# Embedding lookup, pairwise interactions and a three-layer tower

A Trainium2 kernel in raw Bass, and a series of changes to it. Each change is traced through the code, then its result is given.

The kernel takes 512 samples with 27 embedding tables, fetching small tables by one-hot matmuls and the others by indirect DMA into `rows_sb` followed by tensor-engine transposes. The scalar engine writes both kinds into `embT`, whose padded feature slots feed the gram matmuls. The scalar and vector engines copy the diagonal blocks into `blocks`; the vector engine transposes these into `square` and packs the 351 pairs into `feats` beside the dense inputs. Three layers then run through the two banks of `mlp`. The scalar, vector and tensor engines walk one `SCHEDULE`, and counting semaphores guard every ring and bank.

## The inputs

The reference program's inputs, by name, type and shape:

~~~text
dense_ctx: float32 [512, 16]
ids: int32 [512, 27]
tbl_0: float32 [1250, 128]
tbl_1: float32 [1000, 128]
tbl_2: float32 [12500, 128]
tbl_3: float32 [1250, 128]
tbl_4: float32 [125000, 128]
tbl_5: float32 [1000, 128]
tbl_6: float32 [12500, 128]
tbl_7: float32 [1000, 128]
tbl_8: float32 [1000, 128]
tbl_9: float32 [1250, 128]
tbl_10: float32 [1000, 128]
tbl_11: float32 [12500, 128]
tbl_12: float32 [12500, 128]
tbl_13: float32 [12500, 128]
tbl_14: float32 [12500, 128]
tbl_15: float32 [1250, 128]
tbl_16: float32 [1000, 128]
tbl_17: float32 [1000, 128]
tbl_18: float32 [1250, 128]
tbl_19: float32 [12500, 128]
tbl_20: float32 [12500, 128]
tbl_21: float32 [1250, 128]
tbl_22: float32 [1250, 128]
tbl_23: float32 [1250, 128]
tbl_24: float32 [1250, 128]
tbl_25: float32 [1000, 128]
tbl_26: float32 [1250, 128]
W_top1: float32 [367, 512]
b_top1: float32 [512]
W_top2: float32 [512, 256]
b_top2: float32 [256]
W_top3: float32 [256, 1]
~~~

## The kernel

This version passes the check below.

~~~python
from contextlib import ExitStack
import concourse.bass as bass
import concourse.mybir as mybir
import numpy as np
FP32 = mybir.dt.float32
FP32R = mybir.dt.float32r
INT32 = mybir.dt.int32
ALU = mybir.AluOpType
ACT = mybir.ActivationFunctionType
P = 128
BATCH = 512
DIM = 128
ROWS = [1250, 1000, 12500, 1250, 125000, 1000, 12500, 1000, 1000, 1250, 1000, 12500, 12500, 12500,
        12500, 1250, 1000, 1000, 1250, 12500, 12500, 1250, 1250, 1250, 1250, 1000, 1250]
NF = len(ROWS)
DENSE = 16
H1, H2 = 512, 256
TILES = BATCH // P
CHUNK = 125
SELECTED = sorted(sorted(range(NF), key=lambda f: (ROWS[f], f))[:8], key=lambda f: (ROWS[f], f))
LOOKED_UP = [f for f in range(NF) if f not in SELECTED]
SLOTS = LOOKED_UP + SELECTED
NS, NL = len(SELECTED), len(LOOKED_UP)
CHUNKS = [ROWS[f] // CHUNK for f in SELECTED]
MAX_CHUNKS = max(CHUNKS)
FIRST_CHUNK = [sum(CHUNKS[:k]) for k in range(NS + 1)]
FIRST_ONEHOT = [FIRST_CHUNK[k] - k for k in range(NS + 1)]
CHUNK_OF = [FIRST_CHUNK[k] + c for k in range(NS) for c in range(CHUNKS[k] - 1)]
SIZES = sorted(set(CHUNKS))
PER_BANK = 4
LOOKUP_GROUPS = [list(range(g, min(g + PER_BANK, NL))) for g in range(0, NL, PER_BANK)]
NG = len(LOOKUP_GROUPS)
QUAD = 32
SIDE = P // QUAD
GROUPS = P // SIDE
STEP_GROUPS = 8
STEPS = GROUPS // STEP_GROUPS
WIDTH = 4
def pack_plan():
    copies, pairs = [], []
    blocks = range(1, NF, WIDTH)
    for b0 in blocks:
        rows = min(WIDTH, NF - b0)
        copies.append((b0 * QUAD, QUAD, rows, b0))
        pairs += [(a, b) for b in range(b0, b0 + rows) for a in range(b0)]
    for r in range(1, WIDTH):
        inner = [b0 for b0 in blocks if b0 + r < NF]
        copies.append(((1 + r) * QUAD + 1, WIDTH * (QUAD + 1), len(inner), r))
        pairs += [(b0 + x, b0 + r) for b0 in inner for x in range(r)]
    return copies, pairs
COPIES, PAIRS = pack_plan()
NPAIRS = NF * (NF - 1) // 2
FEATURES = NPAIRS + DENSE
K1 = -(-FEATURES // P)
K2, K3 = H1 // P, H2 // P
WRITTEN = [sum(count * width for _, _, count, width in COPIES[:n]) for n in range(len(COPIES) + 1)]
COPIES_OF = [min(n for n, w in enumerate(WRITTEN) if w >= min((k + 1) * P, NPAIRS)) for k in range(K1)]
ROOM = max(first + step * count for first, step, count, _ in COPIES)
WARM_UP = 10
LATE = 0
ONEHOT_RING = 10
TABLE_RING = 2
IDS_RING = 3
def feature_rows():
    at = []
    for a, b in PAIRS:
        i, j = sorted((SLOTS[a], SLOTS[b]))
        at.append(j * (j - 1) // 2 + i)
    return at + list(range(NPAIRS, FEATURES))
def schedule():
    lookups = [("transpose", t, g) for t in range(TILES) for g in range(NG)]
    order = []
    def add(*steps):
        for step in steps:
            if step[0] == "gram" and step[2] == 0:
                while lookups and lookups[0][1] <= step[1]:
                    order.append(lookups.pop(0))
            order.append(step)
    def add_lookups():
        order.append(lookups.pop(0))
    for k in range(NS):
        add(("select", k))
        if k >= LATE:
            add_lookups()
    for t in range(TILES):
        for c in range(STEPS):
            add(("gram", t, c))
            if lookups and lookups[0][1] <= t + 1:
                add_lookups()
            if t == TILES - 1:
                add(*[[("features", t - 1)], [("layer1", t - 1)], [], [("layer2", t - 1), ("layer3", t - 1)]][c])
            elif t:
                add(("features layer1 layer2 layer3".split()[c], t - 1))
    add(*[(stage, TILES - 1) for stage in ("features", "layer1", "layer2", "layer3")])
    return order
SCHEDULE = schedule()
def tower(nc, dense, ids, ids_rows, tables, w1, b1, w2, b2, w3, out):
    with ExitStack() as ctx:
        def sb(name, shape, dt=FP32):
            return ctx.enter_context(nc.sbuf_tensor(name, shape, dt))
        def ps(name, shape):
            return ctx.enter_context(nc.psum_tensor(name, shape, FP32))
        def sem(name):
            return ctx.enter_context(nc.semaphore(name))
        ids_sb = sb("ids_sb", [P, TILES, NF], INT32)
        rows_sb = sb("rows_sb", [P, TILES, NL, DIM])
        ids_all = sb("ids_all", [CHUNK, IDS_RING, BATCH], INT32)
        raw = sb("raw", [CHUNK, TABLE_RING, MAX_CHUNKS * DIM])
        hi = sb("hi", [CHUNK, TABLE_RING, MAX_CHUNKS * DIM], FP32R)
        lo = sb("lo", [CHUNK, TABLE_RING, MAX_CHUNKS * DIM], FP32R)
        onehot = sb("onehot", [CHUNK, ONEHOT_RING, BATCH], FP32R)
        onehot_last = sb("onehot_last", [CHUNK, 2, BATCH], FP32R)
        distance = sb("distance", [CHUNK, BATCH])
        number_i = sb("number_i", [CHUNK, 2, MAX_CHUNKS], INT32)
        number = sb("number", [CHUNK, 2, MAX_CHUNKS])
        minus_last = sb("minus_last", [CHUNK, 2])
        embT = sb("embT", [P, TILES, GROUPS, SIDE, QUAD])
        identity = sb("identity", [P, P])
        blocks = sb("blocks", [P, GROUPS, NF])
        square = sb("square", [P, ROOM])
        feats = sb("feats", [P, 2, K1 * P])
        featsT = sb("featsT", [P, K1 * P])
        h1T = sb("h1T", [P, K2 * P])
        h2T = sb("h2T", [P, K3 * P])
        y_sb = sb("y_sb", [1, BATCH])
        w1_sb = sb("w1_sb", [P, K1, H1])
        w2_sb = sb("w2_sb", [P, K2, H2])
        w3_sb = sb("w3_sb", [P, K3])
        b1_sb = sb("b1_sb", [P, K2])
        b2_sb = sb("b2_sb", [P, K3])
        rowsT = ps("rowsT", [P, 2, BATCH])
        gram = ps("gram", [P, 2, 2, BATCH])
        mlp = ps("mlp", [P, 2, BATCH])
        ids_in = sem("ids_in")
        gathered = [[sem(f"gathered_{t}_{g}") for g in range(NG)] for t in range(TILES)]
        table_in = [sem(f"table_in_{r}") for r in range(TABLE_RING)]
        ids_all_in = [sem(f"ids_all_in_{r}") for r in range(IDS_RING)]
        w_in = sem("w_in")
        dense_in = [sem(f"dense_in_{t}") for t in range(2)]
        out_done = sem("out_done")
        setup = sem("setup")
        number_done = sem("number_done")
        pad_done = sem("pad_done")
        hi_done = sem("hi_done")
        lo_done = sem("lo_done")
        negated = sem("negated")
        onehot_done = sem("onehot_done")
        distance_done = sem("distance_done")
        last_done = sem("last_done")
        chunk_used = sem("chunk_used")
        transposed = sem("transposed")
        lookups_read = sem("lookups_read")
        selected_read = sem("selected_read")
        gram_full = sem("gram_full")
        blocks_act = sem("blocks_act")
        blocks_dve = sem("blocks_dve")
        square_done = sem("square_done")
        packed = sem("packed")
        featsT_full = sem("featsT_full")
        featsT_done = sem("featsT_done")
        l1_full = sem("l1_full")
        h1_done = sem("h1_done")
        l2_full = sem("l2_full")
        h2_done = sem("h2_done")
        l3_full = sem("l3_full")
        y_done = sem("y_done")
        def block_in(n, q):
            rows = gram[q * QUAD:(q + 1) * QUAD, n % 2, :, 0:4 * SIDE * NF]
            return rows.rearrange("p b (g m) -> p b g m", g=4)[:, :, :, q * NF:(q + 1) * NF]
        def block_out(c, q):
            rows = blocks[q * QUAD:(q + 1) * QUAD, c * STEP_GROUPS:(c + 1) * STEP_GROUPS, :]
            return rows.rearrange("p (b g) f -> p b g f", b=2)
        block = ctx.enter_context(nc.Block())
        @block.sync
        def _(sp):
            sp.dma_start(ids_sb[:, :, :], ids.rearrange("(t p) f -> p t f", p=P)).then_inc(ids_in, 16)
            def load_selected(k):
                f, n = SELECTED[k], CHUNKS[k]
                if k >= IDS_RING:
                    sp.wait_ge(onehot_done, FIRST_ONEHOT[k - IDS_RING + 1])
                    sp.wait_ge(distance_done, k - IDS_RING + 1)
                sp.dma_start(ids_all[:, k % IDS_RING, :],
                             ids_rows[f:f + 1, :].broadcast_to([CHUNK, BATCH])).then_inc(ids_all_in[k % IDS_RING], 16)
                if k < TABLE_RING:
                    return
                sp.wait_ge(hi_done, k - TABLE_RING + 1)
                sp.wait_ge(lo_done, k - TABLE_RING + 1)
                sp.dma_start(raw[:, k % TABLE_RING, 0:n * DIM],
                             tables[f].rearrange("(p c) d -> p (c d)", c=n)).then_inc(table_in[k % TABLE_RING], 16)
            load_selected(0)
            load_selected(1)
            sp.dma_start(w1_sb[:, :, :], w1.rearrange("(k p) n -> p k n", p=P)).then_inc(w_in, 16)
            sp.dma_start(w2_sb[:, :, :], w2.rearrange("(k p) n -> p k n", p=P)).then_inc(w_in, 16)
            for dst, src in ((w3_sb, w3), (b1_sb, b1), (b2_sb, b2)):
                sp.dma_start(dst[:, :], src).then_inc(w_in, 16)
            def load_dense(t):
                if t >= 2:
                    sp.wait_ge(featsT_full, t - 1)
                sp.dma_start(feats[:, t % 2, NPAIRS:FEATURES], dense[t * P:(t + 1) * P, :]).then_inc(dense_in[t % 2], 16)
            load_dense(0)
            load_dense(1)
            for k in range(2, NS):
                load_selected(k)
            load_dense(2)
            load_dense(3)
            sp.wait_ge(y_done, TILES)
            sp.dma_start(out.rearrange("n o -> o n"), y_sb[:, :]).then_inc(out_done, 16)
            sp.wait_ge(out_done, 16)
        @block.gpsimd
        def _(pool):
            for n, chunks in enumerate(SIZES):
                pool.iota(number_i[:, n, 0:chunks], pattern=[[1, chunks]], base=0,
                          channel_multiplier=chunks).then_inc(setup, 1)
            pool.memset(identity[:, :], 0.0).then_inc(setup, 1)
            constants = len(SIZES) + 1
            pool.wait_ge(setup, constants)
            pool.affine_select(out=identity[:, :], in_=identity[:, :], compare_op=ALU.not_equal, fill=1.0,
                               base=0, pattern=[[-1, P]], channel_multiplier=1).then_inc(setup, 1)
            pool.wait_ge(ids_in, 16)
            for t in range(TILES):
                for g, group in enumerate(LOOKUP_GROUPS):
                    for n in group:
                        f = LOOKED_UP[n]
                        pool.indirect_dma_start(
                            rows_sb[:, t, n, :], None, tables[f],
                            bass.IndirectOffsetOnAxis(ap=ids_sb[:, t, f:f + 1], axis=0),
                        ).then_inc(gathered[t][g], 16)
        SETUP = len(SIZES) + 2
        @block.scalar
        def _(act):
            def split_hi(k):
                n, r = CHUNKS[k], k % TABLE_RING
                act.wait_ge(table_in[r], 16 * (k // TABLE_RING + 1))
                if k >= TABLE_RING:
                    act.wait_ge(chunk_used, FIRST_CHUNK[k - TABLE_RING + 1])
                    act.wait_ge(lo_done, k - TABLE_RING + 1)
                act.activation(hi[:, r, 0:n * DIM], raw[:, r, 0:n * DIM], ACT.Copy).then_inc(hi_done, 1)
            def read_selected(k):
                act.wait_ge(chunk_used, FIRST_CHUNK[k + 1])
                act.activation(embT[:, :, :, :, NL + k].rearrange("p t g s -> p t s g"),
                               mlp[:, k % 2, :].rearrange("p (t s g) -> p t s g", t=TILES, s=SIDE),
                               ACT.Copy).then_inc(selected_read, 1)
            def read_lookups(t, g):
                group = LOOKUP_GROUPS[g]
                act.wait_ge(transposed, t * NG + g + 1)
                act.activation(embT[:, t, :, :, group[0]:group[-1] + 1].rearrange("p g s f -> p f s g"),
                               rowsT[:, (t * NG + g) % 2, 0:len(group) * P].rearrange(
                                   "p (f s g) -> p f s g", s=SIDE, g=GROUPS),
                               ACT.Copy).then_inc(lookups_read, 1)
            for k in range(TABLE_RING):
                f, n = SELECTED[k], CHUNKS[k]
                act.dma_start(raw[:, k, 0:n * DIM], tables[f].rearrange("(p c) d -> p (c d)", c=n)).then_inc(table_in[k], 16)
            def select_last(k):
                act.wait_ge(ids_all_in[k % IDS_RING], 16 * (k // IDS_RING + 1))
                size = SIZES.index(CHUNKS[k])
                if k:
                    act.wait_ge(last_done, k)
                act.activation(distance[:, :], ids_all[:, k % IDS_RING, :], ACT.Abs,
                               bias=minus_last[:, size:size + 1]).then_inc(distance_done, 1)
                act.wait_ge(distance_done, k + 1)
                if k >= 2:
                    act.wait_ge(chunk_used, FIRST_CHUNK[k - 1])
                act.activation(onehot_last[:, k % 2, :], distance[:, :], ACT.Relu,
                               bias=1.0, scale=-1.0).then_inc(last_done, 1)
            act.wait_ge(number_done, len(SIZES))
            for n, chunks in enumerate(SIZES):
                act.activation(minus_last[:, n:n + 1], number[:, n, chunks - 1:chunks], ACT.Copy,
                               scale=-1.0).then_inc(negated, 1)
            split_hi(0)
            act.wait_ge(negated, len(SIZES))
            select_last(0)
            split_hi(1)
            for step in SCHEDULE:
                if step[0] == "select":
                    if step[1] + 1 < NS:
                        select_last(step[1] + 1)
                    read_selected(step[1])
                    if step[1] + 2 < NS:
                        split_hi(step[1] + 2)
                elif step[0] == "transpose":
                    read_lookups(step[1], step[2])
                elif step[0] == "gram":
                    _, t, c = step
                    n = t * STEPS + c
                    act.wait_ge(gram_full, n + 1)
                    if t and c == 0:
                        act.wait_ge(square_done, t)
                    for q in range(SIDE // 2):
                        act.activation(block_out(c, q), block_in(n, q), ACT.Copy).then_inc(blocks_act, 1)
                elif step[0] == "layer1":
                    t = step[1]
                    act.wait_ge(w_in, 16 * 5)
                    if t:
                        act.wait_ge(l2_full, K3 * t)
                    for m in range(K2):
                        if m % 2 == 0:
                            act.wait_ge(l1_full, 2 * t + m // 2 + 1)
                        act.activation(h1T[:, m * P:(m + 1) * P], mlp[:, m // 2, (m % 2) * P:(m % 2 + 1) * P],
                                       ACT.Relu, bias=b1_sb[:, m:m + 1]).then_inc(h1_done, 1)
                elif step[0] == "layer2":
                    t = step[1]
                    if t:
                        act.wait_ge(l3_full, t)
                    for m in range(K3):
                        act.wait_ge(l2_full, K3 * t + m + 1)
                        act.activation(h2T[:, m * P:(m + 1) * P], mlp[:, m, 0:P], ACT.Relu,
                                       bias=b2_sb[:, m:m + 1]).then_inc(h2_done, 1)
        @block.vector
        def _(dve):
            dve.memset(embT[:, :, :, :, NF:QUAD].rearrange("p t g s f -> p (t g s) f"), 0.0).then_inc(pad_done, 1)
            dve.memset(feats[:, :, FEATURES:K1 * P], 0.0).then_inc(pad_done, 1)
            dve.wait_ge(setup, SETUP)
            for n, chunks in enumerate(SIZES):
                dve.tensor_copy(number[:, n, 0:chunks], number_i[:, n, 0:chunks]).then_inc(number_done, 1)
            def split_lo(k):
                n, r = CHUNKS[k], k % TABLE_RING
                dve.wait_ge(hi_done, k + 1)
                dve.tensor_tensor(lo[:, r, 0:n * DIM], raw[:, r, 0:n * DIM],
                                  hi[:, r, 0:n * DIM], ALU.subtract).then_inc(lo_done, 1)
            def select(k):
                size = SIZES.index(CHUNKS[k])
                dve.wait_ge(ids_all_in[k % IDS_RING], 16 * (k // IDS_RING + 1))
                for c in range(CHUNKS[k] - 1):
                    n = FIRST_ONEHOT[k] + c
                    if n >= ONEHOT_RING:
                        dve.wait_ge(chunk_used, CHUNK_OF[n - ONEHOT_RING] + 1)
                    dve.tensor_scalar(onehot[:, n % ONEHOT_RING, :], ids_all[:, k % IDS_RING, :],
                                      number[:, size, c:c + 1], None, ALU.is_equal).then_inc(onehot_done, 1)
            dve.wait_ge(number_done, len(SIZES))
            for step in SCHEDULE:
                if step[0] == "select":
                    select(step[1])
                    if step[1] == 0:
                        split_lo(0)
                    if step[1] + 1 < NS:
                        split_lo(step[1] + 1)
                elif step[0] == "gram":
                    _, t, c = step
                    n = t * STEPS + c
                    dve.wait_ge(gram_full, n + 1)
                    if t and c == 0:
                        dve.wait_ge(square_done, t)
                    for q in range(SIDE // 2, SIDE):
                        dve.tensor_copy(block_out(c, q), block_in(n, q)).then_inc(blocks_dve, 1)
                    if c < STEPS - 1:
                        continue
                    dve.wait_ge(blocks_act, 2 * STEPS * (t + 1))
                    dve.wait_ge(blocks_dve, 2 * STEPS * (t + 1))
                    if t:
                        dve.wait_ge(packed, len(COPIES) * t)
                    dve.transpose(square[:, 0:NF * QUAD].rearrange("p (j i) -> p j i", i=QUAD),
                                  blocks[:, :, :].rearrange("p g j -> p j g")).then_inc(square_done, 1)
                    dve.wait_ge(square_done, t + 1)
                    if t >= 2:
                        dve.wait_ge(featsT_full, t - 1)
                    at = 0
                    for first, pitch, count, width in COPIES:
                        src = square[:, first:first + pitch * count].rearrange("p (r x) -> p r x", x=pitch)
                        dst = feats[:, t % 2, at:at + count * width].rearrange("p (r x) -> p r x", x=width)
                        dve.tensor_copy(dst, src[:, :, 0:width]).then_inc(packed, 1)
                        at += count * width
                elif step[0] == "features":
                    t = step[1]
                    dve.wait_ge(featsT_full, t + 1)
                    if t:
                        dve.wait_ge(l1_full, 2 * t)
                    dve.tensor_copy(featsT[:, :], mlp[:, 0, 0:K1 * P]).then_inc(featsT_done, 1)
                elif step[0] == "layer3":
                    t = step[1]
                    dve.wait_ge(l3_full, t + 1)
                    dve.tensor_copy(y_sb[:, t * P:(t + 1) * P], mlp[0:1, 0, 0:P]).then_inc(y_done, 1)
        @block.tensor
        def _(pe):
            pe.wait_ge(setup, SETUP)
            for _ in range(WARM_UP):
                pe.matmul(mlp[:, 1, 0:P], identity[:, :], identity[:, :], start=True, stop=True)
            for step in SCHEDULE:
                kind, t = step[0], step[1]
                if kind == "select":
                    k = t
                    r = k % TABLE_RING
                    n = CHUNKS[k]
                    bank = mlp[:, k % 2, :]
                    if k >= 2:
                        pe.wait_ge(selected_read, k - 1)
                    pe.wait_ge(hi_done, k + 1)
                    def moving(c):
                        if c == n - 1:
                            pe.wait_ge(last_done, k + 1)
                            return onehot_last[:, k % 2, :]
                        q = FIRST_ONEHOT[k] + c
                        pe.wait_ge(onehot_done, q + 1)
                        return onehot[:, q % ONEHOT_RING, :]
                    if k == 0:
                        for c in range(n):
                            pe.matmul(bank, hi[:, r, c * DIM:(c + 1) * DIM], moving(c), start=(c == 0), stop=False)
                        pe.wait_ge(lo_done, 1)
                        for c in range(n):
                            pe.matmul(bank, lo[:, r, c * DIM:(c + 1) * DIM], moving(c), start=False,
                                      stop=(c == n - 1)).then_inc(chunk_used, 1)
                        continue
                    pe.wait_ge(lo_done, k + 1)
                    for c in range(n):
                        ones = moving(c)
                        pe.matmul(bank, hi[:, r, c * DIM:(c + 1) * DIM], ones, start=(c == 0), stop=False)
                        pe.matmul(bank, lo[:, r, c * DIM:(c + 1) * DIM], ones, start=False,
                                  stop=(c == n - 1)).then_inc(chunk_used, 1)
                elif kind == "transpose":
                    g = step[2]
                    pe.wait_ge(gathered[t][g], 16 * len(LOOKUP_GROUPS[g]))
                    n = t * NG + g
                    if n >= 2:
                        pe.wait_ge(lookups_read, n - 1)
                    for x, m in enumerate(LOOKUP_GROUPS[g]):
                        last = pe.transpose(rowsT[:, n % 2, x * P:(x + 1) * P], rows_sb[:, t, m, :], identity[:, :])
                    last.then_inc(transposed, 1)
                elif kind == "gram":
                    c = step[2]
                    n = t * STEPS + c
                    if c == 0:
                        pe.wait_ge(pad_done, 2)
                        pe.wait_ge(selected_read, NS)
                        pe.wait_ge(lookups_read, NG * (t + 1))
                    if n >= 2:
                        pe.wait_ge(blocks_act, 2 * (n - 1))
                        pe.wait_ge(blocks_dve, 2 * (n - 1))
                    for g in range(STEP_GROUPS):
                        first = c * STEP_GROUPS + g
                        padded = embT[:, t, first, :, :].rearrange("p s f -> p (s f)")
                        four = embT[:, t, first, :, 0:NF]
                        last = pe.matmul(gram[:, n % 2, g // 4, (g % 4) * SIDE * NF:(g % 4 + 1) * SIDE * NF],
                                         padded, four, start=True, stop=True)
                    last.then_inc(gram_full, 1)
                elif kind == "features":
                    if t:
                        pe.wait_ge(y_done, t)
                    for k in range(K1):
                        if k == K1 - 1:
                            pe.wait_ge(dense_in[t % 2], 16 * (t // 2 + 1))
                        pe.wait_ge(packed, len(COPIES) * t + COPIES_OF[k])
                        last = pe.transpose(mlp[:, 0, k * P:(k + 1) * P], feats[:, t % 2, k * P:(k + 1) * P], identity[:, :])
                    last.then_inc(featsT_full, 1)
                elif kind == "layer1":
                    pe.wait_ge(w_in, 16 * 5)
                    pe.wait_ge(featsT_done, t + 1)
                    for m in range(K2):
                        for k in range(K1):
                            last = pe.matmul(mlp[:, m // 2, (m % 2) * P:(m % 2 + 1) * P], w1_sb[:, k, m * P:(m + 1) * P],
                                             featsT[:, k * P:(k + 1) * P], start=(k == 0), stop=(k == K1 - 1))
                        if m % 2:
                            last.then_inc(l1_full, 1)
                elif kind == "layer2":
                    for m in range(K3):
                        for k in range(K2):
                            pe.wait_ge(h1_done, K2 * t + max(k + 1, 2))
                            last = pe.matmul(mlp[:, m, 0:P], w2_sb[:, k, m * P:(m + 1) * P],
                                             h1T[:, k * P:(k + 1) * P], start=(k == 0), stop=(k == K2 - 1))
                        last.then_inc(l2_full, 1)
                elif kind == "layer3":
                    for k in range(K3):
                        pe.wait_ge(h2_done, K3 * t + k + 1)
                        last = pe.matmul(mlp[0:1, 0, 0:P], w3_sb[:, k:k + 1], h2T[:, k * P:(k + 1) * P],
                                         start=(k == 0), stop=(k == K3 - 1))
                    last.then_inc(l3_full, 1)
def kernel(**inputs):
    import concourse.bacc as bacc
    from concourse.bass_utils import run_bass_kernel_spmd
    def columns(v):
        return np.ascontiguousarray(np.asarray(v).reshape(-1, P).T)
    w1 = np.asarray(inputs["W_top1"])
    w1_rows = np.zeros((K1 * P, H1), w1.dtype)
    w1_rows[:FEATURES] = w1[feature_rows()]
    ids = np.ascontiguousarray(inputs["ids"])
    arrays = {
        "in_dense": np.ascontiguousarray(inputs["dense_ctx"]),
        "in_ids": ids,
        "in_ids_rows": np.ascontiguousarray(ids.T),
        **{f"in_tbl_{f}": np.ascontiguousarray(inputs[f"tbl_{f}"]) for f in range(NF)},
        "in_w1": w1_rows,
        "in_b1": columns(inputs["b_top1"]),
        "in_w2": np.ascontiguousarray(inputs["W_top2"]),
        "in_b2": columns(inputs["b_top2"]),
        "in_w3": columns(inputs["W_top3"]),
    }
    nc = bacc.Bacc("TRN2", target_bir_lowering=False, num_devices=1)
    dram = {name: nc.dram_tensor(name, a.shape, mybir.dt.from_np(a.dtype), kind="ExternalInput").ap()
            for name, a in arrays.items()}
    y = nc.dram_tensor("out_y", (BATCH, 1), FP32, kind="ExternalOutput").ap()
    tower(nc, dram["in_dense"], dram["in_ids"], dram["in_ids_rows"], [dram[f"in_tbl_{f}"] for f in range(NF)],
          dram["in_w1"], dram["in_b1"], dram["in_w2"], dram["in_b2"], dram["in_w3"], y)
    return run_bass_kernel_spmd(nc, [arrays], core_ids=[0]).results[0]["out_y"]
~~~

## The check

Each version is built for the chip and then run in the instruction-level simulator with its race detector on. The run must end, and the outputs must be finite and agree with the reference within bounds. A version can fail by a data race (a PSUM bank conflict among them), a semaphore race, a deadlock, NaN or inf, wrong values, a read of memory that it has not written, or a refusal by the build. The simulator fills memory that was never written with NaN and refuses most reads of bytes that still belong to an earlier tile.

## Change 1, to the kernel above

~~~diff
--- before.py
+++ after.py
@@ -17,7 +17,7 @@
 H1, H2 = 512, 256
 TILES = BATCH // P
 CHUNK = 125
-SELECTED = sorted(sorted(range(NF), key=lambda f: (ROWS[f], f))[:8], key=lambda f: (ROWS[f], f))
+SELECTED = sorted(sorted(range(NF), key=lambda f: (ROWS[f], f))[:9], key=lambda f: (ROWS[f], f))
 LOOKED_UP = [f for f in range(NF) if f not in SELECTED]
 SLOTS = LOOKED_UP + SELECTED
 NS, NL = len(SELECTED), len(LOOKED_UP)
@@ -32,6 +32,7 @@
 NG = len(LOOKUP_GROUPS)
 QUAD = 32
 SIDE = P // QUAD
+USED = (SIDE - 1) * QUAD + NF
 GROUPS = P // SIDE
 STEP_GROUPS = 8
 STEPS = GROUPS // STEP_GROUPS
@@ -56,8 +57,10 @@
 WRITTEN = [sum(count * width for _, _, count, width in COPIES[:n]) for n in range(len(COPIES) + 1)]
 COPIES_OF = [min(n for n, w in enumerate(WRITTEN) if w >= min((k + 1) * P, NPAIRS)) for k in range(K1)]
 ROOM = max(first + step * count for first, step, count, _ in COPIES)
-WARM_UP = 10
-LATE = 0
+WARM_UP = 8
+KEEP_BUSY = 4
+LATE = 1
+SPREAD = [1, 1, 1, 2]
 ONEHOT_RING = 10
 TABLE_RING = 2
 IDS_RING = 3
@@ -85,8 +88,9 @@
     for t in range(TILES):
         for c in range(STEPS):
             add(("gram", t, c))
-            if lookups and lookups[0][1] <= t + 1:
-                add_lookups()
+            for _ in range(SPREAD[c]):
+                if lookups and lookups[0][1] <= t + 1:
+                    add_lookups()
             if t == TILES - 1:
                 add(*[[("features", t - 1)], [("layer1", t - 1)], [], [("layer2", t - 1), ("layer3", t - 1)]][c])
             elif t:
@@ -165,15 +169,14 @@
         l3_full = sem("l3_full")
         y_done = sem("y_done")
         def block_in(n, q):
-            rows = gram[q * QUAD:(q + 1) * QUAD, n % 2, :, 0:4 * SIDE * NF]
+            rows = gram[q * QUAD:min((q + 1) * QUAD, USED), n % 2, :, 0:4 * SIDE * NF]
             return rows.rearrange("p b (g m) -> p b g m", g=4)[:, :, :, q * NF:(q + 1) * NF]
         def block_out(c, q):
-            rows = blocks[q * QUAD:(q + 1) * QUAD, c * STEP_GROUPS:(c + 1) * STEP_GROUPS, :]
+            rows = blocks[q * QUAD:min((q + 1) * QUAD, USED), c * STEP_GROUPS:(c + 1) * STEP_GROUPS, :]
             return rows.rearrange("p (b g) f -> p b g f", b=2)
         block = ctx.enter_context(nc.Block())
         @block.sync
         def _(sp):
-            sp.dma_start(ids_sb[:, :, :], ids.rearrange("(t p) f -> p t f", p=P)).then_inc(ids_in, 16)
             def load_selected(k):
                 f, n = SELECTED[k], CHUNKS[k]
                 if k >= IDS_RING:
@@ -208,6 +211,7 @@
             sp.wait_ge(out_done, 16)
         @block.gpsimd
         def _(pool):
+            pool.dma_start(ids_sb[:, :, :], ids.rearrange("(t p) f -> p t f", p=P)).then_inc(ids_in, 16)
             for n, chunks in enumerate(SIZES):
                 pool.iota(number_i[:, n, 0:chunks], pattern=[[1, chunks]], base=0,
                           channel_multiplier=chunks).then_inc(setup, 1)
@@ -262,11 +266,11 @@
                     act.wait_ge(chunk_used, FIRST_CHUNK[k - 1])
                 act.activation(onehot_last[:, k % 2, :], distance[:, :], ACT.Relu,
                                bias=1.0, scale=-1.0).then_inc(last_done, 1)
+            split_hi(0)
             act.wait_ge(number_done, len(SIZES))
             for n, chunks in enumerate(SIZES):
                 act.activation(minus_last[:, n:n + 1], number[:, n, chunks - 1:chunks], ACT.Copy,
                                scale=-1.0).then_inc(negated, 1)
-            split_hi(0)
             act.wait_ge(negated, len(SIZES))
             select_last(0)
             split_hi(1)
@@ -307,8 +311,6 @@
                                        bias=b2_sb[:, m:m + 1]).then_inc(h2_done, 1)
         @block.vector
         def _(dve):
-            dve.memset(embT[:, :, :, :, NF:QUAD].rearrange("p t g s f -> p (t g s) f"), 0.0).then_inc(pad_done, 1)
-            dve.memset(feats[:, :, FEATURES:K1 * P], 0.0).then_inc(pad_done, 1)
             dve.wait_ge(setup, SETUP)
             for n, chunks in enumerate(SIZES):
                 dve.tensor_copy(number[:, n, 0:chunks], number_i[:, n, 0:chunks]).then_inc(number_done, 1)
@@ -327,9 +329,13 @@
                     dve.tensor_scalar(onehot[:, n % ONEHOT_RING, :], ids_all[:, k % IDS_RING, :],
                                       number[:, size, c:c + 1], None, ALU.is_equal).then_inc(onehot_done, 1)
             dve.wait_ge(number_done, len(SIZES))
+            zeros = {2: embT[:, :, :, :, NF:QUAD].rearrange("p t g s f -> p (t g s) f"),
+                     4: blocks[P - QUAD:P, :, :], 5: feats[:, :, FEATURES:K1 * P]}
             for step in SCHEDULE:
                 if step[0] == "select":
                     select(step[1])
+                    if step[1] in zeros:
+                        dve.memset(zeros[step[1]], 0.0).then_inc(pad_done, 1)
                     if step[1] == 0:
                         split_lo(0)
                     if step[1] + 1 < NS:
@@ -372,8 +378,10 @@
         @block.tensor
         def _(pe):
             pe.wait_ge(setup, SETUP)
-            for _ in range(WARM_UP):
-                pe.matmul(mlp[:, 1, 0:P], identity[:, :], identity[:, :], start=True, stop=True)
+            def keep_busy(times):
+                for _ in range(times):
+                    pe.matmul(mlp[:, 1, 0:P], identity[:, :], identity[:, :], start=True, stop=True)
+            keep_busy(WARM_UP)
             for step in SCHEDULE:
                 kind, t = step[0], step[1]
                 if kind == "select":
@@ -426,9 +434,9 @@
                         pe.wait_ge(blocks_dve, 2 * (n - 1))
                     for g in range(STEP_GROUPS):
                         first = c * STEP_GROUPS + g
-                        padded = embT[:, t, first, :, :].rearrange("p s f -> p (s f)")
+                        padded = embT[:, t, first, :, :].rearrange("p s f -> p (s f)")[:, 0:USED]
                         four = embT[:, t, first, :, 0:NF]
-                        last = pe.matmul(gram[:, n % 2, g // 4, (g % 4) * SIDE * NF:(g % 4 + 1) * SIDE * NF],
+                        last = pe.matmul(gram[0:USED, n % 2, g // 4, (g % 4) * SIDE * NF:(g % 4 + 1) * SIDE * NF],
                                          padded, four, start=True, stop=True)
                     last.then_inc(gram_full, 1)
                 elif kind == "features":
@@ -440,6 +448,8 @@
                         pe.wait_ge(packed, len(COPIES) * t + COPIES_OF[k])
                         last = pe.transpose(mlp[:, 0, k * P:(k + 1) * P], feats[:, t % 2, k * P:(k + 1) * P], identity[:, :])
                     last.then_inc(featsT_full, 1)
+                    if t == TILES - 1:
+                        keep_busy(KEEP_BUSY)
                 elif kind == "layer1":
                     pe.wait_ge(w_in, 16 * 5)
                     pe.wait_ge(featsT_done, t + 1)
~~~

The change selects nine tables, trims gram matmuls to `USED` rows, moves the padding memsets into the select steps, adds one for `blocks`, moves the ids load to the pool queue, retunes the schedule and adds `keep_busy`. Two things are to be checked: whether `pad_done` at 2 covers every memset the gram path needs, and whether `keep_busy` writes `mlp` bank 1 only when no reader needs it.

`zeros` holds memsets under keys 2, 4 and 5 for `embT`, `blocks` and `feats`, and `NS` is 9, so all three are issued before the first gram step. The Trainium skill's page "PSUM — Partial Sum Buffer" calls the VectorE queue strict FIFO, so the first two increments come from `embT` and `blocks`. Gram matmuls read `embT` behind `pe.wait_ge(pad_done, 2)`, and copies into `blocks` wait for `gram_full`. `dve.transpose` thus finds zeros in partitions 123 to 127. The `feats` tail is off the gram path: its reader waits for `packed` at 10, from copies queued behind the third memset.

The first `keep_busy` call precedes every select, and select 1 restarts bank 1 with `start=(c == 0)`. The second follows features of tile 3. Layer 2 of tile 2 last filled bank 1; layer 3 of tile 2, earlier on the tensor engine, waited for `h2_done` at 6, so the scalar engine had read it. `featsT` comes from bank 0. Layer 1 of tile 3 then overwrites bank 1 with `start=(k == 0)`.

Verdict: it passes the check.

Result: the version passed the check.

## Change 2, on top of change 1

~~~diff
--- before.py
+++ after.py
@@ -311,6 +311,8 @@
                                        bias=b2_sb[:, m:m + 1]).then_inc(h2_done, 1)
         @block.vector
         def _(dve):
+            dve.memset(embT[:, :, :, :, NF:QUAD].rearrange("p t g s f -> p (t g s) f"), 0.0).then_inc(pad_done, 1)
+            dve.memset(feats[:, :, FEATURES:K1 * P], 0.0).then_inc(pad_done, 1)
             dve.wait_ge(setup, SETUP)
             for n, chunks in enumerate(SIZES):
                 dve.tensor_copy(number[:, n, 0:chunks], number_i[:, n, 0:chunks]).then_inc(number_done, 1)
@@ -343,6 +345,8 @@
                 elif step[0] == "gram":
                     _, t, c = step
                     n = t * STEPS + c
+                    if n == 0:
+                        dve.wait_ge(pad_done, 3)
                     dve.wait_ge(gram_full, n + 1)
                     if t and c == 0:
                         dve.wait_ge(square_done, t)
@@ -426,7 +430,7 @@
                     c = step[2]
                     n = t * STEPS + c
                     if c == 0:
-                        pe.wait_ge(pad_done, 2)
+                        pe.wait_ge(pad_done, 3)
                         pe.wait_ge(selected_read, NS)
                         pe.wait_ge(lookups_read, NG * (t + 1))
                     if n >= 2:
~~~

The change adds memsets of the `embT` padding and the `feats` tail at the start of the vector stream, keeps those in `zeros`, and makes the vector and tensor engines wait for `pad_done` at 3. Two things are to be checked: whether `pad_done` at 3 means that the memset of `blocks` has finished, and whether the repeated memsets of `embT` and `feats` finish before their readers.

Five memsets now increment `pad_done`: `embT` and `feats` at the start, then `embT`, `blocks` and `feats` in select steps 2, 4 and 5. The Trainium skill's page "PSUM — Partial Sum Buffer" states that the VectorE queue is strict FIFO, so the third increment is the repeated `embT` memset and the value 3 says nothing of `blocks`. Another chain does. The first gram step waits for `selected_read` at 9; the ninth read waits for `chunk_used` at 74; those matmuls wait for `lo_done` at 9, which `split_lo(8)` raises from behind the step 4 and step 5 memsets on the same queue. Copies into `blocks` wait for `gram_full`, so they follow.

The two `embT` memsets are increments 1 and 3, so `pe.wait_ge(pad_done, 3)` covers both. They write slots 27 to 31, while the scalar engine writes 0 to 26. The reader of the `feats` tail is the features transpose with `k` 2, which waits for `packed` at 10; those ten copies are queued behind the step 5 memset.

Verdict: it passes the check.

Result: the version passed the check.

## Change 3, on top of change 2

~~~diff
--- before.py
+++ after.py
@@ -311,8 +311,6 @@
                                        bias=b2_sb[:, m:m + 1]).then_inc(h2_done, 1)
         @block.vector
         def _(dve):
-            dve.memset(embT[:, :, :, :, NF:QUAD].rearrange("p t g s f -> p (t g s) f"), 0.0).then_inc(pad_done, 1)
-            dve.memset(feats[:, :, FEATURES:K1 * P], 0.0).then_inc(pad_done, 1)
             dve.wait_ge(setup, SETUP)
             for n, chunks in enumerate(SIZES):
                 dve.tensor_copy(number[:, n, 0:chunks], number_i[:, n, 0:chunks]).then_inc(number_done, 1)
~~~

The change removes the two memsets at the start of the vector stream, so that only those in `zeros` increment `pad_done`. Two things are to be checked: whether `pad_done` can reach 3 before the first gram step on both waiting engines, and whether that value means that the `embT`, `blocks` and `feats` memsets have all finished.

With the two early lines gone, `pad_done` is raised only by `dve.memset(zeros[step[1]], 0.0).then_inc(pad_done, 1)`, once each for keys 2, 4 and 5. All three are select steps, since `NS` is 9, and `schedule()` places every select before `("gram", 0, 0)`. On the vector engine the memsets therefore precede `dve.wait_ge(pad_done, 3)` in its own stream, with no wait on `pad_done` between them. The selects themselves need table loads, one-hots and scalar reads, none of which awaits `pad_done`. The tensor engine's `pe.wait_ge(pad_done, 3)` also stands at its first gram step, so both waits are met.

Three increments exist in the whole program, one per buffer, so the value 3 leaves no memset outstanding. The gram matmuls read `embT` slots 27 to 31 after it. The vector engine copies into `blocks` after it, and `dve.transpose` reads partitions 123 to 127 as zeros. The features transpose, which follows the gram steps on the tensor engine, reads columns 367 to 383 of `feats` after it.

Verdict: it passes the check.

Result: the version passed the check.

## Change 4, to the kernel above

~~~diff
--- before.py
+++ after.py
@@ -61,6 +61,7 @@
 ONEHOT_RING = 10
 TABLE_RING = 2
 IDS_RING = 3
+FEED_RING = 2
 def feature_rows():
     at = []
     for a, b in PAIRS:
@@ -94,6 +95,7 @@
     add(*[(stage, TILES - 1) for stage in ("features", "layer1", "layer2", "layer3")])
     return order
 SCHEDULE = schedule()
+FEED = {step: n for n, step in enumerate(s for s in SCHEDULE if s[0] in ("select", "transpose"))}
 def tower(nc, dense, ids, ids_rows, tables, w1, b1, w2, b2, w3, out):
     with ExitStack() as ctx:
         def sb(name, shape, dt=FP32):
@@ -128,7 +130,7 @@
         w3_sb = sb("w3_sb", [P, K3])
         b1_sb = sb("b1_sb", [P, K2])
         b2_sb = sb("b2_sb", [P, K3])
-        rowsT = ps("rowsT", [P, 2, BATCH])
+        feed = ps("feed", [P, FEED_RING, BATCH])
         gram = ps("gram", [P, 2, 2, BATCH])
         mlp = ps("mlp", [P, 2, BATCH])
         ids_in = sem("ids_in")
@@ -149,8 +151,7 @@
         last_done = sem("last_done")
         chunk_used = sem("chunk_used")
         transposed = sem("transposed")
-        lookups_read = sem("lookups_read")
-        selected_read = sem("selected_read")
+        feed_read = sem("feed_read")
         gram_full = sem("gram_full")
         blocks_act = sem("blocks_act")
         blocks_dve = sem("blocks_dve")
@@ -235,18 +236,21 @@
                     act.wait_ge(chunk_used, FIRST_CHUNK[k - TABLE_RING + 1])
                     act.wait_ge(lo_done, k - TABLE_RING + 1)
                 act.activation(hi[:, r, 0:n * DIM], raw[:, r, 0:n * DIM], ACT.Copy).then_inc(hi_done, 1)
-            def read_selected(k):
-                act.wait_ge(chunk_used, FIRST_CHUNK[k + 1])
-                act.activation(embT[:, :, :, :, NL + k].rearrange("p t g s -> p t s g"),
-                               mlp[:, k % 2, :].rearrange("p (t s g) -> p t s g", t=TILES, s=SIDE),
-                               ACT.Copy).then_inc(selected_read, 1)
-            def read_lookups(t, g):
-                group = LOOKUP_GROUPS[g]
-                act.wait_ge(transposed, t * NG + g + 1)
-                act.activation(embT[:, t, :, :, group[0]:group[-1] + 1].rearrange("p g s f -> p f s g"),
-                               rowsT[:, (t * NG + g) % 2, 0:len(group) * P].rearrange(
-                                   "p (f s g) -> p f s g", s=SIDE, g=GROUPS),
-                               ACT.Copy).then_inc(lookups_read, 1)
+            def read_feed(step):
+                n = FEED[step]
+                bank = feed[:, n % FEED_RING, :]
+                if step[0] == "select":
+                    act.wait_ge(chunk_used, FIRST_CHUNK[step[1] + 1])
+                    act.activation(embT[:, :, :, :, NL + step[1]].rearrange("p t g s -> p t s g"),
+                                   bank.rearrange("p (t s g) -> p t s g", t=TILES, s=SIDE),
+                                   ACT.Copy).then_inc(feed_read, 1)
+                else:
+                    _, t, g = step
+                    group = LOOKUP_GROUPS[g]
+                    act.wait_ge(transposed, t * NG + g + 1)
+                    act.activation(embT[:, t, :, :, group[0]:group[-1] + 1].rearrange("p g s f -> p f s g"),
+                                   bank[:, 0:len(group) * P].rearrange("p (f s g) -> p f s g", s=SIDE, g=GROUPS),
+                                   ACT.Copy).then_inc(feed_read, 1)
             for k in range(TABLE_RING):
                 f, n = SELECTED[k], CHUNKS[k]
                 act.dma_start(raw[:, k, 0:n * DIM], tables[f].rearrange("(p c) d -> p (c d)", c=n)).then_inc(table_in[k], 16)
@@ -274,11 +278,11 @@
                 if step[0] == "select":
                     if step[1] + 1 < NS:
                         select_last(step[1] + 1)
-                    read_selected(step[1])
+                    read_feed(step)
                     if step[1] + 2 < NS:
                         split_hi(step[1] + 2)
                 elif step[0] == "transpose":
-                    read_lookups(step[1], step[2])
+                    read_feed(step)
                 elif step[0] == "gram":
                     _, t, c = step
                     n = t * STEPS + c
@@ -376,13 +380,15 @@
                 pe.matmul(mlp[:, 1, 0:P], identity[:, :], identity[:, :], start=True, stop=True)
             for step in SCHEDULE:
                 kind, t = step[0], step[1]
+                if step in FEED:
+                    n = FEED[step]
+                    if n >= FEED_RING:
+                        pe.wait_ge(feed_read, n - FEED_RING + 1)
+                    bank = feed[:, n % FEED_RING, :]
                 if kind == "select":
                     k = t
                     r = k % TABLE_RING
                     n = CHUNKS[k]
-                    bank = mlp[:, k % 2, :]
-                    if k >= 2:
-                        pe.wait_ge(selected_read, k - 1)
                     pe.wait_ge(hi_done, k + 1)
                     def moving(c):
                         if c == n - 1:
@@ -408,19 +414,15 @@
                 elif kind == "transpose":
                     g = step[2]
                     pe.wait_ge(gathered[t][g], 16 * len(LOOKUP_GROUPS[g]))
-                    n = t * NG + g
-                    if n >= 2:
-                        pe.wait_ge(lookups_read, n - 1)
                     for x, m in enumerate(LOOKUP_GROUPS[g]):
-                        last = pe.transpose(rowsT[:, n % 2, x * P:(x + 1) * P], rows_sb[:, t, m, :], identity[:, :])
+                        last = pe.transpose(bank[:, x * P:(x + 1) * P], rows_sb[:, t, m, :], identity[:, :])
                     last.then_inc(transposed, 1)
                 elif kind == "gram":
                     c = step[2]
                     n = t * STEPS + c
                     if c == 0:
                         pe.wait_ge(pad_done, 2)
-                        pe.wait_ge(selected_read, NS)
-                        pe.wait_ge(lookups_read, NG * (t + 1))
+                        pe.wait_ge(feed_read, 1 + max(m for s, m in FEED.items() if s[0] == "select" or s[1] == t))
                     if n >= 2:
                         pe.wait_ge(blocks_act, 2 * (n - 1))
                         pe.wait_ge(blocks_dve, 2 * (n - 1))
~~~

The change sends the selected tables and the lookup transposes through one two-bank PSUM ring, `feed`, numbered by `FEED` and released by the single semaphore `feed_read`. Two things are to be checked: whether each wait on `feed_read` frees the bank that the tensor engine writes next, and whether the gram wait covers every select and all lookups of tile `t` in `embT`.

`FEED` numbers 8 selects and 20 transposes from 0 to 27 in schedule order. The scalar engine walks the same `SCHEDULE`, and `read_feed` raises `feed_read` once per step in that order. Step n writes bank n modulo 2, last used by step n - 2. The wait `pe.wait_ge(feed_read, n - FEED_RING + 1)` asks for n - 1, which means that reads 0 to n - 2 are done, so the bank is free. `bank` is taken before `n` becomes `CHUNKS[k]`. The awaited reads need `chunk_used` or `transposed` from earlier tensor steps, and the `select_last` and `split_hi` calls queued before them need no later tensor step, so no circle forms.

With `LATE` at 0, selects hold the even numbers up to 14 and the first eight transposes the odd numbers up to 15. For tile 0 the maximum is 14, so gram waits for 15 and covers transposes 1 to 9. Tiles 1, 2 and 3 end at 17, 22 and 27 and wait for 18, 23 and 28. `add` places every lookup of tile `t` before `("gram", t, 0)`, so each count is reachable and complete.

Verdict: it passes the check.

Result: the version passed the check.

## Change 5, to the kernel above

~~~diff
--- before.py
+++ after.py
@@ -247,9 +247,6 @@
                                rowsT[:, (t * NG + g) % 2, 0:len(group) * P].rearrange(
                                    "p (f s g) -> p f s g", s=SIDE, g=GROUPS),
                                ACT.Copy).then_inc(lookups_read, 1)
-            for k in range(TABLE_RING):
-                f, n = SELECTED[k], CHUNKS[k]
-                act.dma_start(raw[:, k, 0:n * DIM], tables[f].rearrange("(p c) d -> p (c d)", c=n)).then_inc(table_in[k], 16)
             def select_last(k):
                 act.wait_ge(ids_all_in[k % IDS_RING], 16 * (k // IDS_RING + 1))
                 size = SIZES.index(CHUNKS[k])
~~~

The change removes the loop in which the scalar engine issues the loads of the first `TABLE_RING` selected tables into `raw`. Two things are to be checked: whether another DMA fills `raw` slots 0 and 1 for the first tables, and whether `table_in[r]` still reaches the value that `split_hi` awaits for each `k`.

On the sync engine `load_selected(k)` issues the `ids_all` load and then meets `if k < TABLE_RING:` with `return`, so for `k` 0 and 1 it never loads `raw`. The removed loop held the only DMAs that did. Slots 0 and 1 of `raw` stay unfilled, and the first DMA in the program that adds to `table_in[0]` is now the one for `k` 2.

`split_hi(0)` on the scalar engine waits for `table_in[0]` at 16, and the count is 0. The sync engine passes its weight and dense loads and enters `load_selected(2)`, where `sp.wait_ge(hi_done, k - TABLE_RING + 1)` asks for `hi_done` at 1 before it may overwrite slot 0. Only `split_hi(0)` raises that first count. The scalar engine waits for the sync engine's DMA, and the sync engine waits for the scalar engine's split.

The vector engine stops in `split_lo(0)` and the tensor engine in select 0, both on `hi_done` at 1. The counts fall short later too: `table_in[0]` gets 48 from `k` 2, 4 and 6, while `split_hi(6)` awaits 64.

Verdict: it deadlocks.

Result: the version deadlocked.

~~~text
DeadlockException: Deadlock detected!
simulate(): machine quiescent with 16 timeline(s) still parked — deadlock:
  Core 0: ACT waits for SP, SP waits for ACT.
  Core 0: ACT is stuck at I-345 (Activation, kernel.py:237): table_in_0 (Sem121) is 0 and m
~~~
